# A change to a kernel

A Trainium2 kernel in raw Bass. Each change is traced through the code before it is run; then its result is given, and at the end why.

## The inputs

The reference program's inputs, by name, type and shape:

~~~text
x: float32 [100000, 64]
src: int32 [25000]
dst: int32 [25000]
edge_attr_2: float32 [25000, 2]
edge_weight: float32 [25000]
L0_gnn_W1: float32 [192, 64]
L0_gnn_b1: float32 [64]
L0_gnn_g1: float32 [64]
L0_gnn_be1: float32 [64]
L0_gnn_W2: float32 [64, 64]
L0_gnn_b2: float32 [64]
L0_gnn_g2: float32 [64]
L0_gnn_be2: float32 [64]
L0_gnn_W3: float32 [64, 64]
L0_gnn_b3: float32 [64]
L0_gnn_g3: float32 [64]
L0_gnn_be3: float32 [64]
L0_gnn_W4: float32 [64, 64]
L0_gnn_b4: float32 [64]
L0_gnn_g4: float32 [64]
L0_gnn_be4: float32 [64]
L1_gnn_Wf1: float32 [130, 64]
L1_gnn_bf1: float32 [64]
L1_gnn_Ws1: float32 [130, 64]
L1_gnn_bs1: float32 [64]
L1_gnn_gamma1: float32 [64]
L1_gnn_beta1: float32 [64]
L1_gnn_Wf2: float32 [130, 64]
L1_gnn_bf2: float32 [64]
L1_gnn_Ws2: float32 [130, 64]
L1_gnn_bs2: float32 [64]
L1_gnn_gamma2: float32 [64]
L1_gnn_beta2: float32 [64]
~~~

## The kernel

This version passes the check below. Parts that the changes do not touch are left out, as marked.

~~~python
import concourse.bass as bass
from concourse import mybir
from contextlib import ExitStack
F32 = mybir.dt.float32
BF16 = mybir.dt.bfloat16
I32 = mybir.dt.int32
ALU = mybir.AluOpType
ACT = mybir.ActivationFunctionType
AX = mybir.AxisListType
N, E, D = 100000, 25000, 64
P = 128
PN = 128
# ... lines 13 to 16 left out
ECOL = FULL + 1
GC = 8
W = GC * D
GT = 4
EG = ECOL // GT
Q = 4
BW = Q * W
BLK = 32
NB = (NCOL + BLK - 1) // BLK
LASTC = NCOL - BLK * (NB - 1)
STREAM = [(NB + 1) // 2, NB // 2]
# ... lines 28 to 31 left out
UC = 16
UW = UC * D
# ... lines 34 to 44 left out
def wait(eng, sem, value):
    if isinstance(value, int) and value <= 0:
        return
    eng.wait_ge(sem, value)
def past(n, k):
    return not isinstance(n, int) or n >= k
# ... lines 51 to 60 left out
class Steps:
# ... lines 62 to 64 left out
    def begin(self, n):
        if isinstance(n, int) and n == 0:
            self.start, self.loop = self.base, None
        elif isinstance(n, int) and isinstance(self.last, int):
            self.start = self.start + self.count
        else:
            if self.loop is None:
                self.loop = self.last + 1, self.start + self.count, self.count
            first, start, per = self.loop
            self.start = (n - first) * per + start
        self.last = n
        self.count = 0
    def phase(self):
        self.base = self.start + self.count
        self.start, self.count = self.base, 0
# ... lines 80 to 99 left out
def gnn_kernel(nc, x, src, dst, attr, ew, mlp, conv, out, y_tab, x1_tab, agg_tab):
    ctx = ExitStack()
    with ctx:
        def sb(name, shape, dt=F32):
            return ctx.enter_context(nc.sbuf_tensor(name, shape, dt))
# ... lines 105 to 108 left out
        ident = sb("ident", [128, 128])
        ones = sb("ones", [128, 128])
# ... lines 111 to 149 left out
        xc = e_buf[0:P, 1, :].rearrange("p (b w) -> p b w", b=2)
# ... lines 151 to 160 left out
        act_e = v_buf[0:P, 1, :].rearrange("p (a k d) -> p a k d", a=4, k=GT)
# ... lines 162 to 174 left out
        assert max(at[0], at_m) <= EG * W
# ... lines 176 to 178 left out
        h_tab = nc.dram_tensor("h_tab", (EG * P, W), F32).ap()
# ... lines 180 to 187 left out
        r_x = [blk[0][:, k * UW:(k + 1) * UW] for k in range(2)]
        r_a = [blk[1][:, k * UW:(k + 1) * UW] for k in range(2)]
        r_sq, r_o = wide[:, 0:UW], wide[:, UW:2 * UW]
        m_stat = sb("m_stat", [128, 2, 4, Q * GC])
        m_first = sb("m_first", [128, 2, 4, Q * GC])
        zt = sb("zt", [128, W])
        at_t = sb("at_t", [3 * GT, 2, P])
        dve_es = sb("dve_e", [128, 3, GT, D])
        dve_e = dve_es[0:P]
        bn_w = sb("bn_w", [128, 10, D])
        f_stat = sb("f_stat", [128, 7, BLK])
        t_part, t_rest, t_sel, t_row = b_part[:, :, 0:2], b_rest[:, :, 0:2], b_sel[:, :, 0:2], b_row[:, 0:2]
        msg = sb("msg", [P, 2, GT, D])
        bn_x = sb("bn_x", [128, 2, 128])
# ... lines 202 to 208 stand in the diff
            key_ready a_rows0 a_rows1 a_xc a_sq a_hw a_r a_same a_t a_ts a_v a_vals a_sidx a_scattered
            m_x00 m_x01 m_x10 m_x11 m_y0 m_y1 m_z0 m_z1 m_zsq0 m_zsq1 m_zss0 m_zss1
            m_rstd0 m_rstd1 m_fsq0 m_fsq1 m_fss0 m_fss1 m_frs0 m_frs1 m_zn0 m_zn1 m_zt0 m_zt1 m_h0 m_h1 m_back0 m_back1 m_out0 m_out1 m_stored0
            m_stored1 pool_step
            c_slots c_rows0 c_rows1 c_xc c_sq c_hw c_kept0 c_kept1 c_h0 c_h1 c_r c_same c_ht c_zt c_att c_atc c_z c_act c_msg
            c_v c_vals c_scattered dve_back d_in0 d_in1 d_in2 d_in3 loads_conv d_used d_sq d_acc d_red
            bn_ready bn_sum bn_done off_ready
            r_x0 r_x1 r_a0 r_a1 r_xc r_sq r_ss r_h r_p r_sum r_out r_stored r_row r_step row_step
            f_in0 f_in1 f_in2 f_in3 d_first0 d_first1 d_first2 d_first3 f_mul f_p f_sum f_out f_stored0 f_stored1""".split()
        S = {name: sem(name) for name in names}
# ... lines 219 to 230 left out
        def unit_parts(tab, tile, m):
            if not isinstance(m, int) or m < NU - 1:
                return [(main(tab)[:, bass.ds(m * UW, UW)], tile)]
# ... lines 234 to 241 left out
        def b8(ap):
            return ap.unsqueeze(2).to_broadcast([ap.shape[0], ap.shape[1], D])
        def cols(ap):
            return ap.rearrange("p (c d) -> p c d", d=D)
# ... lines 246 to 270 left out
        def _(sp):
# ... lines 272 to 285 left out
            def load_convs(i):
                c = conv[i]
                for h, (wn, bn) in enumerate((("Wf", "bf"), ("Ws", "bs"))):
                    load_conv(w_fs[:, i, h * D:(h + 1) * D], c[wn][0:128, :])
                    for k in range(GT):
                        to = slice(k * 128 + h * D, k * 128 + (h + 1) * D)
# ... lines 292 to 322 left out
            for j in range(TURNS):
                for u in range(2):
                    if exists(j - 1, u):
                        sp.wait_ge(S[f"m_out{u}"], Q * j)
# ... lines 327 to 336 left out
            def load_h(n):
                if n >= 2:
                    sp.wait_ge(S["c_hw"], EG + n - 1)
# ... lines 340 to 342 left out
            for i in range(2):
                if i == 0:
                    for n in range(2):
                        sp.wait_ge(S[f"c_kept{n}"], 16 * ((EG + 1 - n) // 2))
# ... lines 347 to 359 left out
                        for name, tab, tiles in (("r_x", x1_tab, r_x), ("r_a", agg_tab[0], r_a)):
# ... lines 361 to 392 left out
            for b in range(2):
                sp.wait_ge(S[f"f_stored{b}"], 16 * STREAM[b] + (16 if (NB - 1) % 2 == b else 0))
        @block.gpsimd
        def _(pool):
            g = nc.gpsimd
            g.memset(ident[:, :], 0.0).then_inc(S["consts"], 1)
            g.memset(ones[:, :], 1.0).then_inc(S["consts"], 1)
# ... lines 400 to 419 left out
            def waits(*pairs):
                for sem_, x in pairs:
                    wait(pool, sem_, x)
# ... lines 423 to 499 left out
            for u in range(2):
                pool.wait_ge(S[f"m_stored{u}"], 16 * STREAM[u] + (16 if (NB - 1) % 2 == u else 0))
            def c_gather(i, t, e):
                n, k = t // GT, t % GT
                c = i * EG + n
                if k == 0 and e == 0 and c >= 2:
                    pool.wait_ge(S[f"c_rows{c % 2}"], 128 * (c // 2))
                g.indirect_dma_start(
                    out=area[0:P, (2 * t + e) * D:(2 * t + e + 1) * D], out_offset=None,
                    in_=(x1_tab if i == 0 else agg_tab[0])[0:N, :],
                    in_offset=bass.IndirectOffsetOnAxis(ap=end_i[:, e, t:t + 1], axis=0),
                    compute_op=ALU.bypass).then_inc(S[f"c_rows{c % 2}"], 16)
            def c_scatter(i, t):
                g.indirect_dma_start(
                    out=agg_tab[i][:, :], out_offset=bass.IndirectOffsetOnAxis(ap=to_i[:, 0, t:t + 1], axis=0),
                    in_=vals[:, (i * EG + t // GT) % 2, t % GT, 0, :], in_offset=None, compute_op=ALU.add)\
                    .then_inc(S["c_scattered"], 16)
            for i in range(2):
                if i:
                    pool.wait_ge(S["c_xc"], EG)
# ... lines 520 to 526 left out
                for t in range(ECOL):
                    if t % GT == 0:
                        pool.wait_ge(S["c_vals"], i * EG + t // GT + 1)
# ... lines 530 to 532 left out
                    if t % 2 == 0:
                        continue
                    upto = first + (t + 1) * (len(ahead) - first) // (ECOL - 16)
                    for t_, e in ahead[left:upto]:
# ... lines 537 to 550 stand in the diff
        def _(dve):
            v = nc.vector
            step, back = Steps(dve, S["dve_step"]), Steps(dve, S["dve_back"])
            r_step, row_step = Steps(dve, S["r_step"]), Steps(dve, S["row_step"])
            step.begin(0)
# ... lines 556 to 562 left out
            def x_sums(m, q):
                if q == 0:
                    dve.wait_ge(S[f"p_x{m % 3}"], landed(m // 3, m))
                v.tensor_reduce(out=f_stat[:, 0, q * GC:(q + 1) * GC], in_=cols(pre_x[m % 3][:, q * W:(q + 1) * W]),
                                axis=AX.X, op=ALU.add).then_inc(S["p_sum"], 1)
            def x_means(m):
                dve.wait_ge(S["p_sum"], Q * (m + 1))
                step(v.tensor_scalar(out=f_stat[:, 1, :], in0=f_stat[:, 0, :], scalar1=1.0 / D, scalar2=None,
                                     op0=ALU.mult))
            def centre(m, h):
                part = cols(pre_x[m % 3][:, h * 2 * W:(h + 1) * 2 * W])
                v.tensor_tensor(out=part, in0=part, in1=b8(f_stat[:, 1, h * 2 * GC:(h + 1) * 2 * GC]),
                                op=ALU.subtract).then_inc(S["p_xc"], 1)
            def square_sums(m, h):
                dve.wait_ge(S["p_sq"], m + 1)
                v.tensor_reduce(out=f_stat[:, 2, h * 2 * GC:(h + 1) * 2 * GC],
                                in_=cols(pre_sq[:, h * 2 * W:(h + 1) * 2 * W]), axis=AX.X, op=ALU.add)\
                    .then_inc(S["p_ss"], 1)
            def inv_stds(m):
                dve.wait_ge(S["p_ss"], 2 * (m + 1))
                step(v.tensor_scalar(out=f_stat[:, 3, :], in0=f_stat[:, 2, :], scalar1=1.0 / D, scalar2=EPS,
                                     op0=ALU.mult, op1=ALU.add))
# ... lines 585 to 613 left out
            for k in (1, 2):
                step(v.scalar_tensor_tensor(out=b_sel[:, k], in0=b_part[:, k], scalar=ident[0:3, k:k + 1],
                                            in1=b_sel[:, k - 1], op0=ALU.mult, op1=ALU.add))
            for l in range(LAYERS):
                step(v.tensor_copy(b_row[:, l], b_sel[:, 2, l].unsqueeze(1).to_broadcast([3, GC, D])))
# ... lines 619 to 635 left out
            v.scalar_tensor_tensor(out=end_f[:, :, FULL], in0=pad_f[:, :], scalar=is_pad[:, 0:1],
                                   in1=end_f[:, :, FULL], op0=ALU.mult, op1=ALU.add).then_inc(S["edges_ready"], 1)
# ... lines 638 to 642 left out
            step.phase()
            def a_group(n, b):
                step.begin(n)
                st = tiny[:, b]
# ... lines 647 to 655 stand in the diff
                    wait(dve, S["a_t"], 2 * n + h - 1)
                    v.tensor_tensor(out=a_same[h].rearrange("p (e k) i -> p e k i", e=2),
                                    in0=psum[h][0:P, 0:4 * P].unsqueeze(1).unsqueeze(1).to_broadcast([P, 2, 2, 4 * P]),
                                    in1=e_key[:, b, :, 2 * h:2 * h + 2].unsqueeze(3).to_broadcast([P, 2, 2, 4 * P]),
                                    op=ALU.is_equal).then_inc(S["a_same"], 1)
                    dve.wait_ge(S["a_same"], 2 * n + h + 1)
                    for c in range(4):
                        e, k = c // 2, 2 * h + c % 2
                        step(v.tensor_tensor_reduce(
                            out=junk[:, 0:(c + 1) * P], in0=a_same[h][:, c, 0:(c + 1) * P],
                            in1=below[:, 3 - c:4, :].rearrange("p a i -> p (a i)"), scale=1.0, scalar=0.0,
                            op0=ALU.mult, op1=ALU.add, accum_out=repeat[:, b, e, k:k + 1]))
                    if h == 0:
                        dve.wait_ge(S["a_sq"], n + 1)
                        step(v.tensor_reduce(out=st[:, 2, :], in_=cols(sq[:, b]), axis=AX.X, op=ALU.add))
# ... lines 671 to 683 stand in the diff
                step(v.scalar_tensor_tensor(out=tmp[:, 1], in0=repeat[:, b], scalar=1.0, in1=tmp[:, 0],
                                            op0=ALU.min, op1=ALU.mult))
                v.tensor_tensor(out=to_i[:, :, bass.ds(GT * n, GT)], in0=tmp[:, 1], in1=e_key[:, b], op=ALU.add)\
                    .then_inc(S["a_sidx"], 1)
            by_pairs(dve, EG, a_group)
            step.phase()
            def row_sums(u, l, j, q):
                if exists(j, u):
                    dve.wait_ge(S[f"m_zsq{u}"], inner(l, j, q))
                    v.tensor_reduce(out=m_stat[:, u, 0, q * GC:(q + 1) * GC],
                                    in_=z_sq[u][:, q * SQ:(q + 1) * SQ].rearrange("p (c d) -> p c d", d=D + 1),
                                    axis=AX.X, op=ALU.add)\
                        .then_inc(S[f"m_zss{u}"], 1)
            def first_sums(u, j):
                if exists(j, u):
                    for q in range(Q):
                        dve.wait_ge(S[f"m_fsq{u}"], Q * j + q + 1)
                        v.tensor_reduce(out=m_first[:, u, 0, q * GC:(q + 1) * GC],
                                        in_=cols(blk[u][:, q * W:(q + 1) * W]), axis=AX.X, op=ALU.add)\
                            .then_inc(S[f"m_fss{u}"], 1)
            def scale(u, l, j, q):
                if exists(j, u):
# ... lines 706 to 709 left out
                    wait(dve, S[f"m_zt{u}"], nth(l, j, q) - Q)
                    z = psum[4 * u + q][:, :] if l else y_in[u][:, q * W:(q + 1) * W]
                    stat = m_stat if l else m_first
                    v.tensor_tensor(out=cols(z_nrm[u][:, q * W:(q + 1) * W]), in0=cols(z),
                                    in1=b8(stat[:, u, 3, q * GC:(q + 1) * GC]), op=ALU.mult)\
                        .then_inc(S[f"m_zn{u}"], 1)
            def add_input(u, j, jp, q):
                if exists(j, u):
# ... lines 718 to 721 left out
                    v.tensor_tensor(out=x_in[jp][u][:, c], in0=psum[4 * u + q][:, :],
                                    in1=x_in[jp][u][:, c], op=ALU.add).then_inc(S[f"m_out{u}"], 1)
# ... lines 724 to 747 left out
            step.begin(0)
# ... lines 749 to 755 left out
            step.phase()
            by_pairs(dve, TURNS, m_turn, ahead=3)
            step.phase()
            def offset_row(i):
                row_step.begin(i)
                offs = bn_s[0:3, i, 1, :]
                part, rest, sel = t_part[:, :, i], t_rest[:, :, i], t_sel[:, :, i]
                row_step(v.tensor_copy(part[:, 0], offs))
                row_step(v.tensor_tensor(out=rest[:, 0], in0=offs, in1=part[:, 0], op=ALU.subtract))
                row_step(v.tensor_copy(part[:, 1], rest[:, 0]))
                row_step(v.tensor_tensor(out=rest[:, 1], in0=rest[:, 0], in1=part[:, 1], op=ALU.subtract))
                row_step(v.tensor_copy(part[:, 2], rest[:, 1]))
                row_step(v.tensor_scalar(out=sel[:, 0], in0=part[:, 0], scalar1=ident[0:3, 0:1], scalar2=None,
                                         op0=ALU.mult))
                for k in (1, 2):
                    row_step(v.scalar_tensor_tensor(out=sel[:, k], in0=part[:, k], scalar=ident[0:3, k:k + 1],
                                                    in1=sel[:, k - 1], op0=ALU.mult, op1=ALU.add))
                v.tensor_copy(t_row[:, i], sel[:, 2].unsqueeze(1).to_broadcast([3, GC, D])).then_inc(S["r_row"], 1)
            def f_result(m):
                for q in range(Q):
                    c = slice(q * W, (q + 1) * W)
                    dve.wait_ge(S["f_sum"], Q * m + q + 1)
                    if m >= 2:
# ... lines 779 to 784 stand in the diff
                    dve.wait_ge(S["bn_done"], 1)
                    row_step.begin(0)
                    row_step(v.tensor_tensor(out=off_sq[:, :, :], in0=ident[:, :].rearrange("p (h d) -> p h d", h=2),
# ... lines 788 to 793 stand in the diff
                    c = n + base
                    st = tiny[:, b]
                    dve.wait_ge(S[f"c_rows{b}"], (c - b) * 64 + 128)
# ... lines 797 to 809 stand in the diff
                    v.tensor_tensor(out=same[:, b].rearrange("p (h k) i -> p h k i", h=2),
                                    in0=psum[0][0:P, 0:GT * P].rearrange("p (h i) -> p h i", h=2).unsqueeze(2)
                                    .to_broadcast([P, 2, 2, 2 * P]),
                                    in1=e_key[:, b, 0, :].rearrange("p (h k) -> p h k", h=2).unsqueeze(3)
                                    .to_broadcast([P, 2, 2, 2 * P]), op=ALU.is_equal)\
                        .then_inc(S["c_same"], 1)
                    if i == 0:
                        dve.wait_ge(S["c_sq"], c + 1)
# ... lines 818 to 828 stand in the diff
                        hb = b ^ flip
                        dve.wait_ge(S[f"c_h{hb}"], (n - hb) * 8 + 16)
                        wait(dve, S["c_ht"], c - 1)
                        v.tensor_tensor(out=pair(hw[:, b]), in0=cols(xc[:, b]), in1=cols(h_in[:, hb]),
                                        op=ALU.add).then_inc(S["c_hw"], 1)
                def c_back(n, b, base=base):
                    back.begin(n)
# ... lines 836 to 843 stand in the diff
                    wait(dve, S["c_v"], GT * (c - 1))
                    if isinstance(n, int) and n == EG - 1:
                        back(v.tensor_tensor(out=msg[:, b], in0=dve_e[:, 2], in1=dve_e[:, 1], op=ALU.mult))
                        v.tensor_scalar(out=msg[:, b, GT - 1, :], in0=msg[:, b, GT - 1, :], scalar1=is_edge[:, 0:1],
                                        scalar2=None, op0=ALU.mult).then_inc(S["c_msg"], 1)
                    else:
                        v.tensor_tensor(out=msg[:, b], in0=dve_e[:, 2], in1=dve_e[:, 1], op=ALU.mult)\
                            .then_inc(S["c_msg"], 1)
                def r_front(m, b):
                    extra = 16 if isinstance(m, int) and m == NU - 1 else 0
# ... lines 854 to 866 stand in the diff
                        .then_inc(S["r_ss"], 1)
# ... lines 868 to 876 stand in the diff
                    if not isinstance(n, int) or n < NU:
                        if isinstance(n, int) and n == 0:
                            offset_row(0)
                        r_front(n, b ^ flip)
                one_behind(dve, EG, c_front, c_back_and_unit if i else c_back, flip)
                step.phase()
                back.phase()
                for m in range(NB - 1):
# ... lines 885 to 888 left out
                    else:
                        dve.wait_ge(S["d_acc"], n)
                        v.tensor_tensor(out=d_sum, in0=d_sum, in1=d_squares[n % 2], op=ALU.add)\
                            .then_inc(S["d_acc"], 1)
                dve.wait_ge(S["d_acc"], (NB - 1) * (i + 1))
                v.tensor_reduce(out=bn_w[:, 9, :], in_=d_sum.rearrange("p (c d) -> p d c", d=D), axis=AX.X, op=ALU.add)\
# ... lines 895 to 904 stand in the diff
                sums = bn_w[:, 0:4, :].rearrange("p (a h) d -> p a h d", h=2)
                step(v.tensor_tensor(out=bn_w[:, 4:6, :], in0=sums[:, :, 0, :], in1=sums[:, :, 1, :], op=ALU.add))
                step(v.tensor_scalar(out=bn_w[:, 4:6, :], in0=bn_w[:, 4:6, :], scalar1=1.0 / N, scalar2=None,
                                     op0=ALU.mult))
                step(v.tensor_tensor(out=bn_w[:, 6, :], in0=bn_w[:, 5, :], in1=bn_w[:, 5, :], op=ALU.mult))
                step(v.tensor_tensor(out=bn_w[:, 7, :], in0=bn_w[:, 4, :], in1=bn_w[:, 6, :], op=ALU.subtract))
                step(v.tensor_scalar(out=bn_w[:, 7, :], in0=bn_w[:, 7, :], scalar1=0.0, scalar2=EPS,
                                     op0=ALU.max, op1=ALU.add))
                newton(step, bn_w[:, 7, :], bn_w[:, 8, :], bn_w[:, 9, :])
                step(v.tensor_tensor(out=bn_s[:, i, 0, :], in0=bn_w[:, 8, :], in1=bn_gb[:, i, 0, :], op=ALU.mult))
                step(v.tensor_tensor(out=bn_w[:, 9, :], in0=bn_w[:, 5, :], in1=bn_s[:, i, 0, :], op=ALU.mult))
                v.tensor_tensor(out=bn_s[:, i, 1, :], in0=bn_gb[:, i, 1, :], in1=bn_w[:, 9, :],
                                op=ALU.subtract).then_inc(S["bn_done"], 1)
                dve.wait_ge(S["bn_done"], i + 1)
                step.phase()
            offset_row(1)
            for m in range(NB):
# ... lines 922 to 924 left out
                v.tensor_tensor(out=cols(a2_tile(m)), in0=cols(a2_tile(m)),
                                in1=bn_s[:, 1, 0, :].unsqueeze(1).to_broadcast([128, BLK, D]),
                                op=ALU.mult).then_inc(S["f_mul"], 1)
                dve.wait_ge(S["f_mul"], m + 1)
                v.tensor_tensor(out=a2_tile(m), in0=a2_tile(m), in1=l_r[m % 4], op=ALU.add).then_inc(S["f_p"], 1)
# ... lines 930 to 933 left out
        def _(act):
# ... lines 935 to 947 left out
            def copy(o, i_):
                return a.activation(o, i_, ACT.Copy)
            def group_of(table, n):
                return table[:, :, bass.ds(GT * n, GT)]
            def p_squares(m):
                act.wait_ge(S["p_xc"], 2 * (m + 1))
                wait(act, S["p_ss"], 2 * m)
                a.activation(pre_sq, pre_x[m % 3], ACT.Square).then_inc(S["p_sq"], 1)
            def p_evict_t(m, q):
                act.wait_ge(S["p_xt"], Q * m + q + 1)
                wait(act, S["p_z"], Q * (m - 1) + q + 1)
                copy(pre_ht[:, q * W:(q + 1) * W], psum[q][:, :]).then_inc(S["p_ht"], 1)
            def p_evict_z(m, q):
                act.wait_ge(S["p_z"], Q * m + q + 1)
                wait(act, S["p_stored"], 16 * m)
                copy(pre_z[:, q * W:(q + 1) * W], psum[4 + q][:, :]).then_inc(S["p_ze"], 1)
# ... lines 964 to 974 left out
            copy(e_key[:, 0], group_of(end_f, 0)).then_inc(S["key_ready"], 1)
            def a_group(n, b):
                act.wait_ge(S["a_xc"], n + 1)
                a.activation(sq[:, b], xc[:, b], ACT.Square).then_inc(S["a_sq"], 1)
                def keep_sums(h):
                    w = 2 * n + h
                    act.wait_ge(S["a_t"], w + 1)
                    wait(act, S["a_v"], w - 1)
                    copy(s_t[:, h, :], psum[2 + h][:, 0:4 * P]).then_inc(S["a_ts"], 1)
                def keep_values(h):
                    w = 2 * n + h
                    act.wait_ge(S["a_v"], w + 1)
                    wait(act, S["a_scattered"], 64 * (w - 3))
# ... lines 988 to 991 left out
                if not isinstance(n, int) or n + 1 < EG:
                    wait(act, S["a_sidx"], n)
                    copy(e_key[:, 1 - b], group_of(end_f, n + 1)).then_inc(S["key_ready"], 1)
# ... lines 995 to 1000 left out
            def squares(u, l, j):
                if exists(j, u):
                    for q in range(Q):
                        act.wait_ge(S[f"m_z{u}"], inner(l, j, q))
                        wait(act, S[f"m_zss{u}"], inner(l, j, q) - Q)
# ... lines 1006 to 1008 left out
            def first_squares(u, j):
                if exists(j, u):
                    act.wait_ge(S[f"m_y{u}"], 16 * j + final(j, u))
                    for q in range(Q):
                        wait(act, S[f"m_fss{u}"], Q * (j - 1) + q + 1)
# ... lines 1014 to 1039 left out
            for i in range(2):
                base, flip = i * EG, i * EG % 2
                def c_slots(n, b, base=base):
                    c = n + base
                    wait(act, S["c_same"], c - 1)
                    copy(e_key[:, b], group_of(end_f, n)).then_inc(S["c_slots"], 1)
                    wait(act, S["c_att"], c - 1)
                    copy(e_at[:, b, :, 0:2], at_s[:, bass.ds(GT * n, GT), :]).then_inc(S["c_slots"], 1)
# ... lines 1048 to 1050 left out
                def c_body(n, b, i=i, base=base, flip=flip, c_slots=c_slots):
                    c = n + base
                    if i == 0:
                        act.wait_ge(S["c_xc"], c + 1)
                        a.activation(sq[:, b], xc[:, b], ACT.Square).then_inc(S["c_sq"], 1)
                    act.wait_ge(S["c_att"], c + 1)
                    copy(at_t[:, b, :], psum[6][0:3 * GT, 384:384 + P]).then_inc(S["c_atc"], 1)
# ... lines 1058 to 1062 left out
                    wait(act, S["c_z"], c)
# ... lines 1064 to 1068 left out
                    if i and past(n, 1) and (not isinstance(n, int) or n - 1 < NU):
                        r_squares(n - 1, 1 - b ^ flip)
                    if past(n, 1):
                        c_results(n - 1, 1 - b)
                    if i and past(n, 2):
                        r_results(n - 2, b ^ flip)
                def r_squares(m, b):
                    act.wait_ge(S["r_xc"], m + 1)
                    wait(act, S["r_ss"], m)
                    a.activation(r_sq, r_x[b], ACT.Square).then_inc(S["r_sq"], 1)
                def r_results(m, b):
                    for q in range(2):
                        act.wait_ge(S["r_sum"], 2 * m + q + 1)
                        wait(act, S["r_stored"], 16 * m)
                        a.activation(r_o[:, q * W:(q + 1) * W], psum[1 + 2 * q][:, :], ACT.Relu)\
                            .then_inc(S["r_out"], 1)
                def c_messages(n, b, base=base):
                    c = n + base
                    step.begin(n)
                    act.wait_ge(S["c_z"], c + 1)
                    wait(act, S["c_msg"], c)
                    z = psum[4 + b][0:P, :].rearrange("p (k w) -> p k w", w=128)
                    step(a.activation(act_e[:, 1], z[:, :, D:], ACT.Abs))
                    step(a.activation(act_e[:, 2], act_e[:, 1], ACT.Exp, scale=-1.0))
                    a.activation(act_e[:, 3], act_e[:, 2], ACT.Ln, bias=ones[0:P, 0:1])
                    a.activation(act_e[:, 0], z[:, :, 0:D], ACT.Exp, scale=-1.0).then_inc(S["c_act"], 1)
                def c_results(n, b, base=base):
# ... lines 1096 to 1101 stand in the diff
                c_messages(EG - 1, (EG - 1 + flip) % 2)
                if i:
                    r_squares(EG - 1, (EG - 1) % 2)
                c_results(EG - 1, (EG - 1 + flip) % 2)
                if i:
                    for m in range(EG - 2, NU):
                        r_results(m, m % 2)
                step.phase()
                for m in range(NB - 1):
                    n = i * (NB - 1) + m
                    act.wait_ge(*d_loaded(i, m))
                    wait(act, S["d_acc"], n - 1)
                    a.activation(d_squares[n % 2], d_tile(i, m)[:, D_PE * D:], ACT.Square).then_inc(S["d_sq"], 1)
        @block.tensor
        def _(pe):
            t_ = nc.tensor
            pe.wait_ge(S["iota_done"], 3)
            pe.wait_ge(S["w_ready"], 1)
            idp = ident[0:P, 0:P]
            def key_row(b, e, k, bank, at_c):
                return t_.matmul(bank[0:P, at_c:at_c + P], e_key[:, b, e, k:k + 1].to_broadcast([P, P]), idp,
                                 start=True, stop=True)
            def a_keys(n, b, h):
                wait(pe, S["a_same"], 2 * n + h - 1)
# ... lines 1126 to 1128 left out
            def four(bank, source, q):
                for a in range(Q):
                    last = t_.transpose(bank[:, a * 128:(a + 1) * 128],
                                        source[:, q * W + a * 128:q * W + (a + 1) * 128], ident[:, :])
                return last
            def layer(bank, source, l, q):
                t_.matmul(bank[:, :], ones3[:, :], b_row[:, l].rearrange("p c d -> p (c d)"), start=True, stop=False)
# ... lines 1136 to 1140 left out
            for m in range(NB):
                for q in range(Q + 1):
                    if q < Q:
                        pe.wait_ge(S["p_nrm"], Q * m + q + 1)
                        wait(pe, S["p_ht"], Q * (m - 1) + q + 1)
                        four(psum[q], pre_x[m % 3], q).then_inc(S["p_xt"], 1)
                    if q:
                        pe.wait_ge(S["p_ht"], Q * m + q)
                        wait(pe, S["p_ze"], Q * (m - 1) + q)
# ... lines 1150 to 1153 left out
            def a_group(n, b):
                a_keys(n, b, 1)
                pe.wait_ge(S["a_hw"], n + 1)
                def target_sums(h):
                    w = 2 * n + h
                    pe.wait_ge(S["a_same"], w + 1)
                    wait(pe, S["a_ts"], w - 1)
# ... lines 1161 to 1165 left out
                def times_w1(h):
                    w = 2 * n + h
                    pe.wait_ge(S["a_ts"], w + 1)
                    wait(pe, S["a_vals"], w - 1)
# ... lines 1170 to 1187 left out
            def transposes(u, l, j):
                if exists(j, u):
                    for q in range(Q):
                        pe.wait_ge(S[f"m_zn{u}"], nth(l, j, q))
                        if l == 0 and past(j, 1):
                            pe.wait_ge(S[f"m_out{u}"], Q * (j - 1) + q + 1)
# ... lines 1194 to 1214 left out
            for i in range(2):
                base, flip = i * EG, i * EG % 2
                if i == 0:
                    pe.wait_ge(S["loads_conv"], 16 * N_LOADS_CONV)
                    for u in range(2):
                        pe.wait_ge(S[f"m_out{u}"], STREAM[u] * Q)
                else:
                    pe.wait_ge(S["bn_done"], 1)
                def c_keys(n, b, base=base):
                    wait(pe, S["c_same"], n + base)
# ... lines 1225 to 1229 left out
                def r_sums(m, b, q):
# ... lines 1231 to 1235 left out
                    wait(pe, S["r_out"], 2 * (m - 1) + q + 1 if past(m, 1) else 0)
                    t_.matmul(bank[:, :], ones3[:, :], t_row[:, 0].rearrange("p c d -> p (c d)"),
                              start=True, stop=False)
                    t_.matmul(bank[:, :], ident[:, :], r_a[b][:, part], start=False, stop=False)
                    t_.matmul(bank[:, :], ident[:, :], r_x[b][:, part], start=False, stop=True)\
                        .then_inc(S["r_sum"], 1)
                def c_front(n, b, i=i, base=base, flip=flip, c_keys=c_keys):
                    c = n + base
                    wait(pe, S["c_atc"], c)
                    wait(pe, S["c_vals"], c - 1)
                    t_.transpose(psum[6][0:3 * GT, 384:384 + P], e_at[:, b].rearrange("p k a -> p (k a)"), idp)\
                        .then_inc(S["c_att"], 1)
                    pe.wait_ge(S["c_hw"], c + 1)
                    wait(pe, S["c_zt"], c)
                    for k in range(GT):
                        last = t_.transpose(psum[2][:, k * P:(k + 1) * P],
                                            hw[:, b, k].rearrange("p e d -> p (e d)"), idp)
                    last.then_inc(S["c_ht"], 1)
                    if i and past(n, 2):
                        r_sums(n - 2, b ^ flip, 0)
                    pe.wait_ge(S["c_atc"], c + 1)
                    wait(pe, S["c_msg"], c - 1)
                    t_.matmul(psum[4 + b][0:P, :], at_t[:, b, :], w_at[:, i, :], start=True, stop=False)
                    pe.wait_ge(S["c_zt"], c + 1)
                    for k in range(GT):
                        last = t_.matmul(psum[4 + b][0:P, k * 128:(k + 1) * 128], zt[:, k * P:(k + 1) * P],
                                         w_fs[:, i, :], start=False, stop=(k == GT - 1))
                    last.then_inc(S["c_z"], 1)
                    if i and past(n, 2):
                        r_sums(n - 2, b ^ flip, 1)
                    if not isinstance(n, int) or n + 1 < EG:
                        pe.wait_ge(S["c_slots"], 2 * c + 4)
                        c_keys(n + 1, 1 - b)
                def c_back(n, b, base=base):
# ... lines 1270 to 1280 stand in the diff
                            last = t_.matmul(psum[6][0:P, k * D:(k + 1) * D],
                                             same[:, b, k // 2 * 2 + j, k % 2 * P:(k % 2 + 1) * P],
                                             msg[:, b, k // 2 * 2 + j, :], start=j == 0, stop=j == 1)
                        last.then_inc(S["c_v"], 1)
                one_behind(pe, EG, c_front, c_back, flip)
                pe.wait_ge(S["c_same"], EG * (i + 1))
                if i:
                    for m in range(EG - 2, NU):
# ... lines 1289 to 1291 left out
                for m in range(NB):
                    pe.wait_ge(*d_loaded(i, m))
                    pairs = (D_PE if m < NB - 1 else LASTC) // 2
                    for j in range(pairs):
                        pair_ = d_tile(i, m)[:, j * 128:(j + 1) * 128]
                        last = t_.matmul(psum[0][:, 0:128], pair_, pair_, start=m == 0 and j == 0,
# ... lines 1298 to 1301 left out
                t_.matmul(psum[1][:, 0:128], ones[:, :], bn_x[:, 0], start=True, stop=False)
                t_.matmul(psum[1][:, 0:D], ones[:, :], bn_w[:, 9, :], start=False, stop=True)
                last = t_.matmul(psum[1][:, 128:256], ones[:, :], bn_x[:, 1], start=True, stop=True)
                last.then_inc(S["bn_sum"], 1)
            pe.wait_ge(S["r_row"], 2)
            for m in range(NB):
                for q in range(Q):
                    bank, part = psum[4 * (m % 2) + q], slice(q * W, (q + 1) * W)
                    wait(pe, S["f_out"], Q * (m - 2) + q + 1)
                    t_.matmul(bank[:, :], ones3[:, :], t_row[:, 1].rearrange("p c d -> p (c d)"),
# ... lines 1312 to 1335 left out
~~~

## The check

Each version is built for the chip and then run in the instruction-level simulator with its race detector on. The run must end, and the outputs must be finite and agree with the reference within bounds. A version can fail by a data race, a semaphore race, a deadlock, NaN or inf, wrong values, a read of memory that it has not written, or a refusal by the build. The simulator fills memory that was never written with NaN and refuses most reads of bytes that still belong to an earlier tile.

## Change 1, to the kernel above

~~~diff
--- before.py
+++ after.py
@@ -202,7 +202,14 @@
         bn_s = sb("bn_s", [128, 2, 2, D])
         off_sq = sb("off_sq", [128, 2, D])
         off_col = sb("off_col", [128, 1])
+        col_sums = sb("col_sums", [128, EG])
+        col_sum = sb("col_sum", [128, 1])
         psum = [ctx.enter_context(nc.psum_tensor(f"bank{k}", [128, 512], F32)) for k in range(8)]
+        p_scale = psum[7][:, 128:128 + D]
+        p_mean = [psum[7][0:P, 256 + 8 * b:264 + 8 * b] for b in range(2)]
+        p_rstd = [psum[7][0:P, 288 + 8 * b:296 + 8 * b] for b in range(2)]
+        p_umean, p_urstd = psum[7][:, 320:320 + UC], psum[7][:, 352:352 + UC]
+        p_one = psum[7][:, 384:385]
         names = """act_step pool_passed w_zero edges_ready pads_zero pads_ready w_ready consts iota_done loads_ends loads_edges loads_g loads_w zero_tile
             agg_clear dve_step
             p_x0 p_x1 p_x2 gain_ready p_sum p_xc p_sq p_ss p_nrm p_xt p_ht p_z p_ze p_stored
@@ -537,14 +544,15 @@
                         c_gather(i, t_, e)
                     left = max(left, min(upto, len(ahead)))
                 assert left == len(ahead)
-        def newton(step, var, y, t):
+        def newton(step, var, y, t, to=None):
             v = nc.vector
             step(v.tensor_scalar(out=y.bitcast(I32), in0=var.bitcast(I32), scalar1=-0.5, scalar2=MAGIC,
                                  op0=ALU.mult, op1=ALU.add))
-            for _ in range(3):
+            for k in range(3):
                 step(v.scalar_tensor_tensor(out=t, in0=y, scalar=-0.5, in1=y, op0=ALU.mult, op1=ALU.mult))
                 step(v.tensor_tensor(out=t, in0=t, in1=var, op=ALU.mult))
-                step(v.scalar_tensor_tensor(out=y, in0=t, scalar=1.5, in1=y, op0=ALU.add, op1=ALU.mult))
+                step(v.scalar_tensor_tensor(out=to if to is not None and k == 2 else y, in0=t, scalar=1.5, in1=y,
+                                            op0=ALU.add, op1=ALU.mult))
         def pair(rows_b):
             return rows_b.rearrange("p k e d -> p (k e) d")
         @block.vector
@@ -647,9 +655,9 @@
                 dve.wait_ge(S[f"a_rows{b}"], (n - b) * 64 + 128)
                 ends = cols(area[0:P, bass.ds(n * W, W)])
                 step(v.tensor_reduce(out=st[:, 0, :], in_=ends, axis=AX.X, op=ALU.add))
-                step(v.tensor_scalar(out=st[:, 1, :], in0=st[:, 0, :], scalar1=1.0 / D, scalar2=None,
+                step(v.tensor_scalar(out=p_mean[b], in0=st[:, 0, :], scalar1=1.0 / D, scalar2=None,
                                      op0=ALU.mult))
-                v.tensor_tensor(out=cols(xc[:, b]), in0=ends, in1=b8(st[:, 1, :]),
+                v.tensor_tensor(out=cols(xc[:, b]), in0=ends, in1=b8(p_mean[b]),
                                 op=ALU.subtract).then_inc(S["a_xc"], 1)
                 for h in range(2):
                     dve.wait_ge(S["a_r"], 2 * n + h + 1)
@@ -671,13 +679,13 @@
                         step(v.tensor_scalar(out=st[:, 3, :], in0=st[:, 2, :], scalar1=1.0 / D, scalar2=EPS,
                                              op0=ALU.mult, op1=ALU.add))
                         newton(step, st[:, 3, :], st[:, 4, :], st[:, 5, :])
-                        step(v.tensor_tensor(out=st[:, 6, :].rearrange("p (k e) -> p k e", e=2),
+                        step(v.tensor_tensor(out=p_rstd[b].rearrange("p (k e) -> p k e", e=2),
                                              in0=st[:, 4, :].rearrange("p (k e) -> p k e", e=2),
                                              in1=ew_s[:, bass.ds(GT * n, GT)].unsqueeze(2)
                                              .to_broadcast([P, GT, 2]), op=ALU.mult))
                         wait(dve, S["a_t"], 2 * (n - 1))
                         v.scalar_tensor_tensor(out=pair(hw[:, b]), in0=cols(xc[:, b]), scalar=0.0,
-                                               in1=b8(st[:, 6, :]), op0=ALU.max, op1=ALU.mult)\
+                                               in1=b8(p_rstd[b]), op0=ALU.max, op1=ALU.mult)\
                             .then_inc(S["a_hw"], 1)
                 tmp = r_tmp[:, b]
                 step(v.tensor_tensor(out=tmp[:, 0], in0=spare[:, :, :], in1=e_key[:, b], op=ALU.subtract))
@@ -779,6 +787,11 @@
                         dve.wait_ge(S[f"f_stored{m % 2}"], 16 * (m // 2))
                     v.scalar_tensor_tensor(out=blk[m % 2][:, c], in0=psum[4 * (m % 2) + q][:, :], scalar=0.0,
                                            in1=l_x1[m % 4][:, c], op0=ALU.max, op1=ALU.add).then_inc(S["f_out"], 1)
+            for u in range(2):
+                dve.wait_ge(S[f"m_out{u}"], STREAM[u] * Q)
+            step.begin(0)
+            step(v.memset(p_one, 1.0))
+            step.phase()
             for i in range(2):
                 base, flip = i * EG, i * EG % 2
                 if i:
@@ -788,6 +801,7 @@
                                              in1=bn_s[:, 0, 1, :].unsqueeze(1).to_broadcast([128, 2, D]), op=ALU.mult))
                     v.tensor_reduce(out=off_col[:, :], in_=off_sq[:, :, :].rearrange("p h d -> p (h d)"), axis=AX.X,
                                     op=ALU.add).then_inc(S["off_ready"], 1)
+                    row_step(v.tensor_copy(p_scale, bn_s[:, 0, 0, :]))
                     row_step.phase()
                 def c_front(n, b, i=i, base=base, flip=flip):
                     step.begin(n)
@@ -797,13 +811,13 @@
                     ends = cols(area[0:P, bass.ds(n * W, W)])
                     if i == 0:
                         step(v.tensor_reduce(out=st[:, 0, :], in_=ends, axis=AX.X, op=ALU.add))
-                        step(v.tensor_scalar(out=st[:, 1, :], in0=st[:, 0, :], scalar1=1.0 / D, scalar2=None,
+                        step(v.tensor_scalar(out=p_mean[b], in0=st[:, 0, :], scalar1=1.0 / D, scalar2=None,
                                              op0=ALU.mult))
-                        v.tensor_tensor(out=cols(xc[:, b]), in0=ends, in1=b8(st[:, 1, :]),
+                        v.tensor_tensor(out=cols(xc[:, b]), in0=ends, in1=b8(p_mean[b]),
                                         op=ALU.subtract).then_inc(S["c_xc"], 1)
                     else:
                         v.tensor_tensor(out=cols(xc[:, b]), in0=ends,
-                                        in1=bn_s[0:P, 0, 0, :].unsqueeze(1).to_broadcast([P, GC, D]),
+                                        in1=p_scale[0:P, :].unsqueeze(1).to_broadcast([P, GC, D]),
                                         op=ALU.mult).then_inc(S["c_xc"], 1)
                     dve.wait_ge(S["c_r"], c + 1)
                     wait(dve, S["c_v"], GT * (c - 1))
@@ -818,11 +832,11 @@
                         step(v.tensor_reduce(out=st[:, 2, :], in_=cols(sq[:, b]), axis=AX.X, op=ALU.add))
                         step(v.tensor_scalar(out=st[:, 3, :], in0=st[:, 2, :], scalar1=1.0 / D, scalar2=EPS,
                                              op0=ALU.mult, op1=ALU.add))
-                        newton(step, st[:, 3, :], st[:, 4, :], st[:, 5, :])
+                        newton(step, st[:, 3, :], st[:, 4, :], st[:, 5, :], p_rstd[b])
                         wait(dve, S["c_ht"], c - 1)
                         wait(dve, S[f"c_kept{b}"], (n - b) * 8)
                         v.scalar_tensor_tensor(out=pair(hw[:, b]), in0=cols(xc[:, b]), scalar=0.0,
-                                               in1=b8(st[:, 4, :]), op0=ALU.max, op1=ALU.mult)\
+                                               in1=b8(p_rstd[b]), op0=ALU.max, op1=ALU.mult)\
                             .then_inc(S["c_hw"], 1)
                     else:
                         dve.wait_ge(S["c_xc"], c + 1)
@@ -836,8 +850,8 @@
                     c = n + base
                     dve.wait_ge(S["c_act"], c + 1)
                     z = psum[4 + b][0:P, :].rearrange("p (k w) -> p k w", w=128)
-                    back(v.tensor_scalar(out=dve_e[:, 0], in0=act_e[:, 0], scalar1=1.0, scalar2=None,
-                                         op0=ALU.add))
+                    back(v.tensor_tensor(out=dve_e[:, 0], in0=act_e[:, 0],
+                                         in1=p_one[0:P, :].unsqueeze(2).to_broadcast([P, GT, D]), op=ALU.add))
                     back(v.reciprocal(out=dve_e[:, 1], in_=dve_e[:, 0]))
                     back(v.scalar_tensor_tensor(out=dve_e[:, 2], in0=z[:, :, D:], scalar=0.0, in1=act_e[:, 3],
                                                 op0=ALU.max, op1=ALU.add))
@@ -854,13 +868,13 @@
                     dve.wait_ge(S[f"r_x{b}"], (m - b) * 8 + 16 + extra)
                     r_step.begin(m)
                     r_step(v.tensor_reduce(out=f_stat[:, 0, 0:UC], in_=cols(r_x[b]), axis=AX.X, op=ALU.add))
-                    r_step(v.tensor_scalar(out=f_stat[:, 0, 0:UC], in0=f_stat[:, 0, 0:UC], scalar1=1.0 / D,
+                    r_step(v.tensor_scalar(out=p_umean, in0=f_stat[:, 0, 0:UC], scalar1=1.0 / D,
                                            scalar2=None, op0=ALU.mult))
-                    v.tensor_tensor(out=cols(r_x[b]), in0=cols(r_x[b]), in1=b8(f_stat[:, 0, 0:UC]),
+                    v.tensor_tensor(out=cols(r_x[b]), in0=cols(r_x[b]), in1=b8(p_umean),
                                     op=ALU.subtract).then_inc(S["r_xc"], 1)
                     dve.wait_ge(S[f"r_a{b}"], (m - b) * 8 + 16 + extra)
                     v.tensor_tensor(out=cols(r_a[b]), in0=cols(r_a[b]),
-                                    in1=bn_s[:, 0, 0, :].unsqueeze(1).to_broadcast([128, UC, D]),
+                                    in1=p_scale.unsqueeze(1).to_broadcast([128, UC, D]),
                                     op=ALU.mult).then_inc(S["r_p"], 1)
                     dve.wait_ge(S["r_sq"], m + 1)
                     v.tensor_reduce(out=f_stat[:, 2, 0:UC], in_=cols(r_sq), axis=AX.X, op=ALU.add)\
@@ -868,9 +882,9 @@
                     dve.wait_ge(S["r_ss"], m + 1)
                     r_step(v.tensor_scalar(out=f_stat[:, 3, 0:UC], in0=f_stat[:, 2, 0:UC], scalar1=1.0 / D,
                                            scalar2=EPS, op0=ALU.mult, op1=ALU.add))
-                    newton(r_step, f_stat[:, 3, 0:UC], f_stat[:, 4, 0:UC], f_stat[:, 5, 0:UC])
+                    newton(r_step, f_stat[:, 3, 0:UC], f_stat[:, 4, 0:UC], f_stat[:, 5, 0:UC], p_urstd)
                     v.scalar_tensor_tensor(out=cols(r_x[b]), in0=cols(r_x[b]), scalar=0.0,
-                                           in1=b8(f_stat[:, 4, 0:UC]), op0=ALU.max, op1=ALU.mult)\
+                                           in1=b8(p_urstd), op0=ALU.max, op1=ALU.mult)\
                         .then_inc(S["r_h"], 1)
                 def c_back_and_unit(n, b, c_back=c_back, flip=flip):
                     c_back(n, b)
@@ -895,10 +909,12 @@
                     .then_inc(S["d_red"], 1)
                 dve.wait_ge(S["loads_conv"], 16 * N_LOADS_CONV)
                 step.begin(0)
+                dve.wait_ge(S["c_vals"], (i + 1) * EG)
+                step(v.tensor_reduce(out=col_sum[:, :], in_=col_sums[:, :], axis=AX.X, op=ALU.add))
                 dve.wait_ge(S["d_used"], NB * (i + 1))
                 v.tensor_tensor(out=bn_x[:, 0], in0=psum[0][:, 0:128], in1=ident[:, :], op=ALU.mult)\
                     .then_inc(S["bn_ready"], 1)
-                v.tensor_scalar(out=bn_x[:, 1], in0=ident[:, :], scalar1=psum[7][:, 0:1], scalar2=None,
+                v.tensor_scalar(out=bn_x[:, 1], in0=ident[:, :], scalar1=col_sum[:, 0:1], scalar2=None,
                                 op0=ALU.mult).then_inc(S["bn_ready"], 1)
                 dve.wait_ge(S["bn_sum"], i + 1)
                 step(v.tensor_copy(bn_w[:, 0:4, :], psum[1][:, 0:256].rearrange("p (a d) -> p a d", d=D)))
@@ -1096,6 +1112,7 @@
                     c = n + base
                     wait(act, S["c_scattered"], 16 * GT * (c - 1))
                     act.wait_ge(S["c_v"], GT * (c + 1))
+                    copy(col_sums[:, bass.ds(n, 1)], psum[6][:, 256:257])
                     copy(vals[:, b, :, 0, :], psum[6][0:P, 0:GT * D].rearrange("p (k d) -> p k d", d=D))\
                         .then_inc(S["c_vals"], 1)
                 by_pairs(act, EG, c_body, ahead=3, first=4, flip=flip)
@@ -1270,11 +1287,10 @@
                     c = n + base
                     pe.wait_ge(S["c_msg"], c + 1)
                     flat = msg[:, b].rearrange("p k d -> p (k d)")
+                    wait(pe, S["c_vals"], c)
                     for h in range(2):
-                        t_.matmul(psum[7][:, 0:1], flat[:, h * 128:(h + 1) * 128], ones[0:P, 0:1],
-                                  start=not past(n, 1) and h == 0,
-                                  stop=isinstance(n, int) and n == EG - 1 and h == 1)
-                    wait(pe, S["c_vals"], c)
+                        t_.matmul(psum[6][:, 256:257], flat[:, h * 128:(h + 1) * 128], ones[0:P, 0:1],
+                                  start=h == 0, stop=h == 1)
                     pe.wait_ge(S["c_same"], c + 1)
                     for k in range(GT):
                         for j in range(2):
~~~

### Trace

1. The hunks in order.
 - Allocation: `col_sums` [128, EG], `col_sum` [128, 1], and names inside bank 7: `p_scale` columns 128–191, `p_mean` 256–271, `p_rstd` 288–303, `p_umean` 320–335, `p_urstd` 352–367, `p_one` 384.
 - `newton`: optional last output `to`.
 - `a_group`: mean and weighted rstd go to bank 7.
 - Before the convolution loop: two `m_out` waits and a memset of `p_one`.
 - Layer 1: copy of `bn_s[:, 0, 0, :]` to `p_scale`.
 - `c_front`, `c_back`, `r_front`: bank 7 operands.
 - Batch-norm block: wait on `c_vals`, reduce of `col_sums`, scalar from `col_sum`.
 - ScalarE `c_results`: one more copy from `psum[6][:, 256:257]`.
 - TensorE `c_back`: column sums move from bank 7 to bank 6, and the `c_vals` wait moves ahead of them.

2. Sizes. E = 25000 gives FULL = 195 if it is E // P, ECOL = 196, EG = 49. The SBUF growth is 49·4 + 4 = 200 bytes a partition before any rounding. The total cannot be formed from the printed lines. The bank 7 ranges do not overlap: 192 ≤ 256, 272 ≤ 288, 304 ≤ 320, 336 ≤ 352, 368 ≤ 384, and column 0 is no longer used.

3. Are the bank 7 operands legal? The Trainium skill says that a VectorE instruction may take at most one tensor input from PSUM, a second being read as zeros.
 - Centring: `in0=ends` SBUF, `in1=b8(p_mean[b])` PSUM.
 - `hw`: `xc` SBUF, `p_rstd` PSUM.
 - `c_back`: `act_e` SBUF, `p_one` PSUM. The later op with `z` in PSUM has `act_e[:, 3]` in SBUF.
 - Units: `r_x`, `r_a` in SBUF with one PSUM input.
 - Last `newton` step: `t` and `y` are SBUF and only the output is PSUM. Earlier iterations keep `y`, so nothing reads `to` as `y`.
 All writes are fp32. `p_one` goes [128,1] to [128,1,1] to [128,4,64], expanding size-1 dimensions only. Nothing here is refused.

4. Who else is in bank 7 in the edge stage? Before it, `p_evict_z` copies `psum[4 + q]`, bank 7 at q = 3. Group 0 of `a_group` writes `p_mean[0]` after `dve.wait_ge(S["a_rows0"], 128)`. The wait that orders this write after that copy is left out, so this link is inferred. Printed edge-stage banks are 0 and 1 (keys) and 2 and 3 (target sums). The output bank of `times_w1` is left out; no printed line puts it in 7. Afterwards the MLP writes bank 7 for u = 1, q = 3. PE has by then passed `pe.wait_ge(S["a_hw"], n + 1)` up to n = 48, and `a_hw` is posted by the instruction reading `p_rstd`, so that reuse is ordered.

5. Does the `p_one` memset collide with the MLP tail? The DVE waits `m_out{u} >= STREAM[u] * Q`, 13·4 = 52 and 12·4 = 48. These increments come from its own `add_input`, which reads `psum[4*u+q]` after PE's writes. They precede the waits in program order and match PE's own waits, so they can be met. `step.begin(0)` starts from base, the memset counts one, and `step.phase()` advances base. Only the DVE's relative counts shift, and the next `step.begin(0)` in `c_front` starts from the new base.

6. Does bank 7 survive both layers with only the DVE using it? Printed convolution banks are 0 (keys), 2 (`c_ht`), 4+b (`c_z`), 6, and 1 and 3 for `r_results`. The statistics use 0 and 1. The old code kept a running sum in bank 7 until batch norm, with PE accumulating in it; those matmuls are gone, so a PE-against-DVE collision there is removed. `p_one` therefore reaches layer 1 intact. The last phase writes bank 7 at m = 1, q = 3 only after `pe.wait_ge(S["r_row"], 2)`, posted by the DVE after all its uses.

7. Is `p_scale` written before it is read? In layer 1 the DVE waits `bn_done >= 1`, then runs `row_step(v.tensor_copy(p_scale, ...))` with the step wait, then `row_step.phase()`. The first reader is `c_front(0)`. `offset_row(0)` calls `row_step.begin(0)`, taking the advanced base. The other bank 7 values are likewise written through `step` or `r_step` before their readers.

8. Bank 6 now holds values 0–255, column sum 256, attributes 384–511. Does a start there destroy another sum? The skill says that `first_mm` clears written-bits over the whole 2 KiB bank but not data. In `c_back` the h = 0 and h = 1 matmuls are adjacent; then each k runs j = 0, j = 1 adjacently. No group is open when another starts, so finished data stays readable.

9. Does PE write bank 6 while ScalarE reads it? For c = 0 the `c_vals` wait is skipped and no earlier results read exists. For c = 1 it needs `c_vals >= 1`; for c = 97, 97. That increment sits on the `vals` copy issued after the `col_sums` copy, on an engine the skill calls strict FIFO. The code already relies on this form: `act_e[:, 3]` has no increment and is published by the next activation's `c_act`. The attribute copy is closed by `pe.wait_ge(S["c_atc"], c + 1)` in `c_front` of the same group. A following `c_front` transpose waits `c_vals >= c - 1`, covering every back of the same layer issued before it if the front of n precedes the back of n − 1. The body of `one_behind` is left out, but its name and these counts agree.

10. ScalarE reads column 256 after `c_v >= GT*(c+1)`. The column sums precede the `c_v` matmuls on PE, and matmuls complete in program order. The read is ordered.

11. Could the moved `c_vals` wait hang? It was already in `c_back` before the `c_v` matmuls; only the column sums move behind it. No printed wait needs those sums alone, so no cycle appears.

12. Are all columns of `col_sums` written? `c_results(n - 1)` runs from n = 1, and the tail calls `c_results(EG - 1)`, so columns 0 to 48 are filled in each layer. The DVE waits `c_vals >= 49`, then 98. The ScalarE path to the last one needs scatters of earlier groups and `c_v`, none of it behind this DVE wait. Layer 1 overwrites column 0 only after PE passed `bn_done >= 1`, later than the DVE's reduce.

13. Values: 49 group sums are added, the same total in another order. `tensor_scalar` add of 1.0 becomes an add of `p_one`. The padding mask at n = 48 is unchanged. Differences are rounding only.

14. Weighing: no printed line gives a fault. The riskiest new access is the column sum in bank 6 beside ScalarE's reads, closed by `wait(pe, S["c_vals"], c)` placed before it. Remaining doubt lies in the unseen bank of `times_w1`, the unseen wait behind the first `p_mean[0]` write and the SBUF total. The forecast is that the version should pass.

Verdict before the run: it passes the check (chance of passing: 83 in 100).

### Result

The version passed the check. It also gave the right result on a Trainium2 chip.

## Why change 1 passed

A near version failed with a data race:

~~~text
PsumBankConflict: PSUM bank conflict (core 0): DVE WRITE(bank7) and the earlier PE WRITE(bank7) both use PSUM bank 7, partitions 0-31, and nothing orders them: the earlier instruction is PE instruction #5610 and engine DVE is only synchronized with PE instructions through #5595.
Prior Instruction I-20893 :  PE Matmult out=[dt.float32@bank7_set:[[512, 128], [1, 1]]] in=[dt.float32@ones_set:[[128, 128], [1, 1]], dt.float32@msg_set+128:[[512, 128], [1, 128]]] start_tensor_calc=False stop_tensor_calc=False tile_size=(128, 128) tile_position=(0, 0) 
[cut]
~~~

From that version to this one:

~~~diff
--- before.py
+++ after.py
@@ -203,4 +203,6 @@
         off_sq = sb("off_sq", [128, 2, D])
         off_col = sb("off_col", [128, 1])
+        col_sums = sb("col_sums", [128, EG])
+        col_sum = sb("col_sum", [128, 1])
         psum = [ctx.enter_context(nc.psum_tensor(f"bank{k}", [128, 512], F32)) for k in range(8)]
         p_scale = psum[7][:, 128:128 + D]
@@ -908,8 +910,10 @@
                 dve.wait_ge(S["loads_conv"], 16 * N_LOADS_CONV)
                 step.begin(0)
+                dve.wait_ge(S["c_vals"], (i + 1) * EG)
+                step(v.tensor_reduce(out=col_sum[:, :], in_=col_sums[:, :], axis=AX.X, op=ALU.add))
                 dve.wait_ge(S["d_used"], NB * (i + 1))
                 v.tensor_tensor(out=bn_x[:, 0], in0=psum[0][:, 0:128], in1=ident[:, :], op=ALU.mult)\
                     .then_inc(S["bn_ready"], 1)
-                v.tensor_scalar(out=bn_x[:, 1], in0=ident[:, :], scalar1=psum[7][:, 0:1], scalar2=None,
+                v.tensor_scalar(out=bn_x[:, 1], in0=ident[:, :], scalar1=col_sum[:, 0:1], scalar2=None,
                                 op0=ALU.mult).then_inc(S["bn_ready"], 1)
                 dve.wait_ge(S["bn_sum"], i + 1)
@@ -1109,4 +1113,5 @@
                     wait(act, S["c_scattered"], 16 * GT * (c - 1))
                     act.wait_ge(S["c_v"], GT * (c + 1))
+                    copy(col_sums[:, bass.ds(n, 1)], psum[6][:, 256:257])
                     copy(vals[:, b, :, 0, :], psum[6][0:P, 0:GT * D].rearrange("p (k d) -> p k d", d=D))\
                         .then_inc(S["c_vals"], 1)
@@ -1283,9 +1288,8 @@
                     pe.wait_ge(S["c_msg"], c + 1)
                     flat = msg[:, b].rearrange("p k d -> p (k d)")
+                    wait(pe, S["c_vals"], c)
                     for h in range(2):
-                        t_.matmul(psum[7][:, 0:1], flat[:, h * 128:(h + 1) * 128], ones[0:P, 0:1],
-                                  start=not past(n, 1) and h == 0,
-                                  stop=isinstance(n, int) and n == EG - 1 and h == 1)
-                    wait(pe, S["c_vals"], c)
+                        t_.matmul(psum[6][:, 256:257], flat[:, h * 128:(h + 1) * 128], ones[0:P, 0:1],
+                                  start=h == 0, stop=h == 1)
                     pe.wait_ge(S["c_same"], c + 1)
                     for k in range(GT):
~~~

The riskiest move is giving VectorE operands in bank 7, which PE had also been writing. The message states the rule: a DVE write to bank 7 and an earlier PE write there, partitions 0-31, with nothing ordering them. The Trainium skill says the same by bank and quadrant, so disjoint columns do not help.

In the near version `c_back` kept accumulating into `psum[7][:, 0:1]`. The printed PE matmul reads `msg_set+128`, the h = 1 half for b = 0. The DVE instruction is cut. It is likely the `p_mean[b]` write of a later layer 0 `c_front`, which stands before its `wait(dve, S["c_v"], GT * (c - 1))`; the bank 7 writes of the units are not excluded.

Here `t_.matmul(psum[6][:, 256:257], ...` takes PE out of bank 7 in both layers. In bank 6, `wait(pe, S["c_vals"], c)` now stands before that write. ScalarE copies column 256 just before the `vals` copy that posts `c_vals`, after `c_v` says PE is done. Each group has its own start and stop, and `col_sums` keeps one column per group. The DVE waits for `(i + 1) * EG` before reducing them.

The trace in hindsight. The forecast was right. Step 6 decided it: the bank 7 matmuls are gone, which is the collision that stopped the near version. Steps 8 to 12 close the move to bank 6: `c_vals` of 1 at c = 1, 97 at c = 97, and 49 then 98 for the DVE. 

Step 4 rested on left-out lines (the wait that orders the first `p_mean[0]` write after `p_evict_z`, the bank of `times_w1`), and step 9 on the body of `one_behind`. FULL and NCOL behind 49, 52 and 48 are not printed either. The pass settles the doubts over the build, the SBUF total and these orders as the checker sees them. The separate chip run shows a right result there.

To carry over. When VectorE operands move into a PSUM bank, list every PE write to that bank during the same phase, at any column, and find the wait between each pair. When the PE output moves to another bank to free it, check that the wait on that bank's readers now stands before the moved matmul.
